# Deeper slot rotation (SLOTS and HFIRST) in the grouped two-layer GNN kernel

A Trainium2 kernel in raw Bass, reviewed for correctness before it was run.

## The reference

~~~python
import numpy as np
import jax
import jax.numpy as jnp
def _softmax(x, axis=-1):
    return jax.nn.softmax(x, axis=axis)
def _gelu(x):
    return jax.nn.gelu(x, approximate=True)
def _silu(x):
    return jax.nn.silu(x)
def _sigmoid(x):
    return jax.nn.sigmoid(x)
def _layernorm(x, axis=-1, eps=1e-05):
    m = jnp.mean(x, axis=axis, keepdims=True)
    v = jnp.var(x, axis=axis, keepdims=True)
    return (x - m) / jnp.sqrt(v + eps)
def _scatter_add(tgt, idx, src, axis=0):
    return tgt.at[idx].add(src)
def _segment_sum(src, seg, n):
    return jax.ops.segment_sum(src, seg, n)
kernel_name = 'mk_gnn_resnorm_d1_gnn_r32_f482c8'
def setup_inputs(seed: int=0):
    np.random.seed(seed)
    _w = jnp.asarray
    def _rec_inputs():
        import jax
        import jax.numpy as jnp
        _gk = jax.random.key(seed)
        x = -0.0001006 + 1 * jax.random.normal(jax.random.fold_in(_gk, 1), (50000, 96), jnp.float32)
        src = jax.random.randint(jax.random.fold_in(_gk, 2), (50000,), 0, 50000, jnp.int32)
        dst = jax.random.randint(jax.random.fold_in(_gk, 3), (50000,), 0, 50000, jnp.int32)
        _o = jnp.argsort(dst, stable=True)
        src = src[_o]
        dst = dst[_o]
        edge_attr_32 = 0.000196303 + 1.00016 * jax.random.normal(jax.random.fold_in(_gk, 11), (50000, 32), jnp.float32)
        return (x, src, dst, edge_attr_32)
    x, src, dst, edge_attr_32 = _rec_inputs()
    def _L0_gnn_setup():
        import jax, jax.numpy as jnp
        import numpy as np
        N, E = (50000, 25000)
        DIN = DOUT = 96
        DE = 32
        def _egnn_conv(x, src, dst, edge_attr, W_msg, W_edge, W_root, b):
            msg = x[src] @ W_msg + edge_attr @ W_edge
            agg = jax.ops.segment_max(msg, dst, num_segments=x.shape[0])
            agg = jnp.where(jnp.isneginf(agg), 0.0, agg)
            return agg + x @ W_root + b
        key = jax.random.key(seed)
        ks = jax.random.split(key, 10)
        rn = lambda k, sh, sc: jax.random.normal(k, sh, jnp.float32) * sc
        return {'X': rn(ks[0], (N, DIN), 1.0), 'edge_index': jax.random.randint(ks[1], (2, E), 0, N, jnp.int32), 'edge_attr': rn(ks[2], (E, DE), 1.0), 'W1_msg': rn(ks[3], (DIN, DOUT), DIN ** (-0.5)), 'W1_edge': rn(ks[4], (DE, DOUT), DE ** (-0.5)), 'W1_root': rn(ks[5], (DIN, DOUT), DIN ** (-0.5)), 'b1': jnp.zeros((DOUT,), jnp.float32), 'W2_msg': rn(ks[6], (DOUT, DOUT), DOUT ** (-0.5)), 'W2_edge': rn(ks[7], (DE, DOUT), DE ** (-0.5)), 'W2_root': rn(ks[8], (DOUT, DOUT), DOUT ** (-0.5)), 'b2': jnp.zeros((DOUT,), jnp.float32)}
    _L0_gnn_all = _L0_gnn_setup()
    _L0_gnn_in = {k: v for k, v in _L0_gnn_all.items() if k in ('W1_msg', 'W1_edge', 'W1_root', 'b1', 'W2_msg', 'W2_edge', 'W2_root', 'b2')}
    del _L0_gnn_all
    return {'x': x, 'src': src, 'dst': dst, 'edge_attr_32': edge_attr_32, 'L0_gnn_W1_msg': _L0_gnn_in['W1_msg'], 'L0_gnn_W1_edge': _L0_gnn_in['W1_edge'], 'L0_gnn_W1_root': _L0_gnn_in['W1_root'], 'L0_gnn_b1': _L0_gnn_in['b1'], 'L0_gnn_W2_msg': _L0_gnn_in['W2_msg'], 'L0_gnn_W2_edge': _L0_gnn_in['W2_edge'], 'L0_gnn_W2_root': _L0_gnn_in['W2_root'], 'L0_gnn_b2': _L0_gnn_in['b2']}
def reference(x, src, dst, edge_attr_32, L0_gnn_W1_msg, L0_gnn_W1_edge, L0_gnn_W1_root, L0_gnn_b1, L0_gnn_W2_msg, L0_gnn_W2_edge, L0_gnn_W2_root, L0_gnn_b2):
    import jax
    import jax.numpy as jnp
    def _L0_gnn_ref(X, edge_index, edge_attr, W1_msg, W1_edge, W1_root, b1, W2_msg, W2_edge, W2_root, b2):
        import jax, jax.numpy as jnp
        import numpy as np
        N, E = (50000, 25000)
        DIN = DOUT = 96
        DE = 32
        def _egnn_conv(x, src, dst, edge_attr, W_msg, W_edge, W_root, b):
            msg = x[src] @ W_msg + edge_attr @ W_edge
            agg = jax.ops.segment_max(msg, dst, num_segments=x.shape[0])
            agg = jnp.where(jnp.isneginf(agg), 0.0, agg)
            return agg + x @ W_root + b
        src, dst = (edge_index[0], edge_index[1])
        c1 = jax.nn.leaky_relu(_egnn_conv(X, src, dst, edge_attr, W1_msg, W1_edge, W1_root, b1))
        c2 = jax.nn.leaky_relu(_egnn_conv(c1, src, dst, edge_attr, W2_msg, W2_edge, W2_root, b2))
        return c2
    edge_index = jnp.stack([src, dst])
    x = _layernorm(x + _L0_gnn_ref(x, edge_index, edge_attr_32, L0_gnn_W1_msg, L0_gnn_W1_edge, L0_gnn_W1_root, L0_gnn_b1, L0_gnn_W2_msg, L0_gnn_W2_edge, L0_gnn_W2_root, L0_gnn_b2), axis=-1)
    return x
_drawn_inputs = setup_inputs
def setup_inputs(seed=0):
    import zlib
    import numpy as np
    out = dict(_drawn_inputs(seed))
    spreads = {'L0_gnn_b1': (0.0, 0.1), 'L0_gnn_b2': (0.0, 0.1)}
    factors = {}
    for name, (base, spread) in spreads.items():
        noise = np.random.default_rng([zlib.crc32(name.encode()), seed]).standard_normal(out[name].shape)
        drawn = base * np.exp(spread * noise) if base else spread * noise
        out[name] = jnp.asarray(drawn.astype(out[name].dtype))
    for name, factor in factors.items():
        out[name] = (out[name] * factor).astype(out[name].dtype)
    return out
~~~

## The kernel before

This version passed the check below.

Parts that the change does not touch are left out, as marked.

~~~python
from contextlib import ExitStack
import concourse.bass as bass
from concourse import mybir
NODES = 50000
EDGES = 50000
D = 96
DE = 32
P = 128
U = 4
GROUP = P * U
GROUPS = -(-NODES // GROUP)
LAST_PARTS = (NODES - (GROUPS - 1) * GROUP) // U
SLOTS = 4
LOOPS = GROUPS // SLOTS
COLS = GROUPS * U
HP = 125
HT = EDGES // HP
HSTEPS = 8
HFIRST = 2
SPLIT = (HFIRST + HT // HSTEPS) // SLOTS
LOOKED1 = GROUPS - 1 - SPLIT * SLOTS + 1
ROWS2 = 2
COLS2 = COLS // ROWS2
SLOPE = 0.01
EPS = 1e-5
BARRED = -3.3895e38
assert EDGES == NODES and HP * HT == EDGES and LAST_PARTS * U + (GROUPS - 1) * GROUP == NODES
assert SPLIT * SLOTS == HFIRST + HT // HSTEPS and LOOKED1 + SPLIT * SLOTS == GROUPS
class Group:
    def __init__(self, i, j, late=False):
        self.i, self.j, self.late = i, j, late
        self.index = i * SLOTS + j
        self.static = isinstance(i, int)
        self.slot = j % SLOTS
        self.pair = j % 2
        self.parts = LAST_PARTS if self.static and self.index == GROUPS - 1 else P
        self.width = self.parts * U
        self.start = self.index * GROUP
        self.round = i + j // SLOTS
        self.pair_round = i * 2 + j // 2
    def back(self, n):
        if self.static and self.index < n:
            return None
        return Group(self.i, self.j - n, self.late)
    def on(self, n):
        if self.static and self.index + n >= GROUPS:
            return None
        return Group(self.i, self.j + n, self.late)
def each_group(eng, body, between=None):
    for j in range(SLOTS):
        body(Group(0, j))
    with eng.Fori(1, SPLIT) as i:
        for j in range(SLOTS):
            body(Group(i, j))
    if between:
        between()
    with eng.Fori(SPLIT, LOOPS) as i:
        for j in range(SLOTS):
            body(Group(i, j, True))
    for j in range(LOOPS * SLOTS, GROUPS):
        body(Group(0, j, True))
def build_gnn(nc, x, src, dst, attr, w1_msg, w1_edge, w1_root, b1, w2_msg, w2_edge, w2_root, b2, out):
    f32, bf16 = mybir.dt.float32, mybir.dt.bfloat16
    i32, i16 = mybir.dt.int32, mybir.dt.int16
    ALU, ACT, AX = mybir.AluOpType, mybir.ActivationFunctionType, mybir.AxisListType
    barred = nc.dram_tensor("barred", (EDGES,), bf16, kind="Internal").ap()
    src_rows = nc.dram_tensor("src_rows", (GROUPS * GROUP,), bf16, kind="Internal").ap()
    maxima = nc.dram_tensor("maxima", (EDGES + P, 2 * D), f32, kind="Internal").ap()
    src_side = nc.dram_tensor("src_side", (GROUPS, P, GROUP), f32, kind="Internal").ap()
    maxima_halves = maxima.rearrange("e (h d) -> (e h) d", h=2)
    def group_rows(array, g):
        return array[bass.ds(g.start, g.width), :].rearrange("(p u) d -> p u d", u=U)
    def side_of(g, first, last):
        return src_side[bass.ds(g.index, 1), first:last, 0:g.width].rearrange("o p c -> (o p) c")
    with ExitStack() as ctx:
        def make(stack):
            def sb(name, shape, dt=f32):
                return stack.enter_context(nc.sbuf_tensor(name, shape, dt))
            def ps(name, shape, dt=f32):
                return stack.enter_context(nc.psum_tensor(name, shape, dt))
            def sem(name):
                return stack.enter_context(nc.semaphore(name))
            return sb, ps, sem
        sb, ps, sem = make(ctx)
        ident = sb("ident", [P, P])
        w1 = sb("w1", [P, D])
        w2 = sb("w2", [P, D])
        root1 = sb("root1", [D, D])
        root2 = sb("root2", [D + 1, D])
        bias1 = sb("bias1", [D, 1])
        node_last = sb("node_last", [P, COLS], i32)
        with ExitStack() as edges:
            sb, ps, sem = make(edges)
            bars = sb("bars", [D, EDGES], bf16)
            src_last = sb("src_last", [P, COLS + U])
            src_col = sb("src_col", [P, COLS])
            iota = sb("iota", [P, COLS], i16)
            row_of = sb("row_of", [P, ROWS2])
            high = sb("high", [P, GROUPS, U], bf16)
            low = sb("low", [P, GROUPS, U], bf16)
            src_row = [sb(f"src_row{n}", [P, GROUP], bf16) for n in range(SLOTS)]
            src_hot = sb("src_hot", [P, ROWS2, GROUP], bf16)
            unused = sb("unused", [P, U, COLS2])
            picked = ps("picked", [P, U, 256])
            src_row_loaded = [sem(f"src_row_loaded{n}") for n in range(SLOTS)]
            src_hot_ready, picked_ready, looked_up = sem("src_hot_ready"), sem("picked_ready"), sem("looked_up")
            def load_src_row(sp, m):
                sp.wait_ge(src_hot_ready, m.index + 1)
                sp.dma_start(src_row[m.slot][:, :], src_rows[bass.ds(m.start, GROUP)].partition_broadcast(P))\
                    .then_inc(src_row_loaded[m.slot], 16)
            def hot_rows(dve, m):
                dve.wait_ge(src_row_loaded[m.slot], (m.round + 1) * 16)
                if not m.static or m.index >= 1:
                    dve.wait_ge(picked_ready, m.index)
                for k in range(ROWS2):
                    last = nc.vector.tensor_scalar(src_hot[:, k, :], src_row[m.slot][:, :], row_of[:, k:k + 1],
                                                   None, ALU.is_equal)
                last.then_inc(src_hot_ready, 1)
            def pick_rows(pe, m):
                pe.wait_ge(src_hot_ready, SLOTS + m.index + 1)
                if not m.static or m.index >= 1:
                    pe.wait_ge(looked_up, m.index)
                for u in range(U):
                    for k in range(ROWS2):
                        for part in (high, low):
                            last = nc.tensor.matmul(picked[:, u, 0:COLS2], src_hot[:, k, u:GROUP:U],
                                                    part[:, k:GROUPS:ROWS2, :], start=(k == 0 and part is high),
                                                    stop=(k == ROWS2 - 1 and part is low))
                last.then_inc(picked_ready, 1)
            def pick_columns(dve, m):
                dve.wait_ge(picked_ready, m.index + 1)
                for u in range(U):
                    last = nc.vector.scalar_tensor_tensor(
                        out=unused[:, u, :], in0=iota[:, 0:COLS2], scalar=src_col[:, bass.ds(m.index * U + u, 1)],
                        in1=picked[:, u, 0:COLS2], op0=ALU.is_equal, op1=ALU.mult,
                        accum_out=src_last[:, bass.ds(m.index * U + u, 1)])
                last.then_inc(looked_up, 1)
            def running_maximum(g, scan, messages):
                prev = g.back(1)
                first = 0.0 if prev is None else scan[prev.pair][:, GROUP - 1:GROUP]
                return nc.vector.tensor_tensor_scan(scan[g.pair][:, 0:g.width], bars[:, bass.ds(g.start, g.width)],
                                                    messages[:, 0:g.width], first, ALU.add, ALU.max)
            with ExitStack() as phase:
                sb, ps, sem = make(phase)
                WIDE = D + DE
                index = [sb(f"index{n}", [P, U], i32) for n in range(SLOTS)]
                item = [sb(f"item{n}", [P, U, WIDE]) for n in range(SLOTS)]
                feat = [sb(f"feat{n}", [P, GROUP]) for n in range(2)]
                scan = [sb(f"scan{n}", [D, GROUP]) for n in range(2)]
                side = [sb(f"side{n}", [D, GROUP]) for n in range(2)]
                rows = [sb(f"rows{n}", [P, U, 2 * D]) for n in range(2)]
                item_t = [ps(f"item_t{n}", [P, GROUP]) for n in range(2)]
                messages = ps("messages", [D, GROUP])
                roots = ps("roots", [D, GROUP])
                rows_t = ps("rows_t", [P, U, D])
                index_loaded = [sem(f"index_loaded{n}") for n in range(SLOTS)]
                attr_loaded = [sem(f"attr_loaded{n}") for n in range(SLOTS)]
                bars_loaded = [sem(f"bars_loaded{n}") for n in range(SLOTS)]
                gathered = [sem(f"gathered{n}") for n in range(SLOTS)]
                transposed, feat_ready = sem("transposed"), sem("feat_ready")
                messages_ready, roots_ready = sem("messages_ready"), sem("roots_ready")
                scanned, side_ready = sem("scanned"), sem("side_ready")
                rows_back, rows_ready = sem("rows_back"), sem("rows_ready")
                rows_stored = [sem(f"rows_stored{n}") for n in range(2)]
                side_stored = [sem(f"side_stored{n}") for n in range(2)]
                pool_step, halves_cleared = sem("pool_step"), sem("halves_cleared")
                dst_i = sb("dst_i", [HP, HT], i32)
                dst_prev = sb("dst_prev", [HP, HT], i32)
                src_i = sb("src_i", [HP, HT], i32)
                src_all = sb("src_all", [P, COLS], i32)
                src_code = sb("src_code", [HP, HT], bf16)
                bar = sb("bar", [HP, HT], bf16)
                code_a = sb("code_a", [HP, HT], i32)
                code_b = sb("code_b", [HP, HT], i32)
                code_c = sb("code_c", [HP, HT], i32)
                part_a = sb("part_a", [P, COLS], i32)
                part_b = sb("part_b", [P, COLS], i32)
                row_code = sb("row_code", [HP, HT], bf16)
                col_code = sb("col_code", [HP, HT])
                iota_rows = sb("iota_rows", [HP, P, HSTEPS], bf16)
                rows_hot = [sb(f"rows_hot{n}", [HP, P, HSTEPS], bf16) for n in range(2)]
                cols_hot = [sb(f"cols_hot{n}", [HP, HSTEPS, COLS], bf16) for n in range(2)]
                before = sb("before", [P, P])
                ones = sb("ones", [P, P])
                zero = sb("zero", [P, 2 * D])
                none_i = sb("none_i", [P, 1], i32)
                none = sb("none", [P, 1])
                none1 = sb("none1", [P, 1])
                counts = sb("counts", [P, GROUPS, U])
                row_sum = sb("row_sum", [P, GROUPS])
                total = sb("total", [P, GROUPS])
                zeros = sb("zeros", [P, GROUPS])
                running = sb("running", [P, GROUPS])
                base = sb("base", [P, GROUPS])
                cum = sb("cum", [P, GROUPS, U])
                filled = sb("filled", [P, GROUPS, U])
                hist = ps("hist", [P, COLS])
                dst_loaded, src_loaded, src_all_loaded = sem("dst_loaded"), sem("src_loaded"), sem("src_all_loaded")
                weights_loaded = sem("weights_loaded")
                bar_ready, bar_stored = sem("bar_ready"), sem("bar_stored")
                code_ready, code_stored = sem("code_ready"), sem("code_stored")
                made, const_ready, ident_ready, step = sem("made"), sem("const_ready"), sem("ident_ready"), sem("step")
                hot_ready, hot_used = sem("hot_ready"), sem("hot_used")
                counted, sums_ready, row_sums = sem("counted"), sem("sums_ready"), sem("row_sums")
                sums_read, zero_stored = sem("sums_read"), sem("zero_stored")
                block = phase.enter_context(nc.Block())
                @block.sync
                def _(sp):
                    def load(g):
                        if g.back(SLOTS):
                            sp.wait_ge(gathered[g.slot], g.round * 64)
                        sp.dma_start(index[g.slot][0:g.parts, :],
                                     src[bass.ds(g.start, g.width)].rearrange("(p u) -> p u", u=U))\
                            .then_inc(index_loaded[g.slot], 16)
                        if g.static and g.index == 0:
                            sp.dma_start(dst_i[:, :], dst.rearrange("(p t) -> p t", t=HT)).then_inc(dst_loaded, 16)
                            sp.dma_start(dst_prev[1:HP, :], dst[HT - 1:EDGES - 1].rearrange("(p t) -> p t", t=HT))\
                                .then_inc(dst_loaded, 16)
                            sp.dma_start(dst_prev[0:1, 1:HT], dst[0:HT - 1].rearrange("(p t) -> p t", p=1))\
# ... lines 220 to 293 left out
                def _(pe):
# ... lines 295 to 328 left out
                    def body(g):
                        arrive(g)
                        if not g.late and g.back(HFIRST + 1):
                            count(g.back(HFIRST + 1))
                        if g.late and not (g.static and g.index == GROUPS - 1):
                            pick_rows(pe, Group(g.i, g.j - SPLIT * SLOTS))
# ... lines 335 to 352 left out
                def _(dve):
# ... lines 354 to 389 left out
                    def body(g):
# ... lines 391 to 394 left out
                        v.tensor_copy(feat[g.pair][:, 0:g.width], item_t[g.pair][:, 0:g.width]).then_inc(feat_ready, 1)
                        if not g.late and g.back(HFIRST):
                            one_hots(g.back(HFIRST))
                        if g.late:
                            m = Group(g.i, g.j - SPLIT * SLOTS)
# ... lines 400 to 815 left out
_INS = ["x", "src", "dst", "edge_attr_32", "L0_gnn_W1_msg", "L0_gnn_W1_edge", "L0_gnn_W1_root", "L0_gnn_b1",
        "L0_gnn_W2_msg", "L0_gnn_W2_edge", "L0_gnn_W2_root", "L0_gnn_b2"]
def kernel(**inputs):
# ... lines 819 to 824 left out
    for name in _INS:
        a = _np.ascontiguousarray(inputs[name])
        arrays[f"in_{name}"] = a
        args.append(nc.dram_tensor(f"in_{name}", a.shape, _mybir.dt.from_np(a.dtype), kind="ExternalInput").ap())
    args.append(nc.dram_tensor("out_0", (NODES, D), _mybir.dt.float32, kind="ExternalOutput").ap())
# ... lines 830 to 832 left out
~~~

## The change

The change doubles the number of rotating per-slot buffers and semaphores for index loads, gathers, edge attributes and source rows from four to eight, so that more DMAs can be in flight ahead of the compute engines. The loops now unroll eight groups per trip. HFIRST moves from 2 to 6 so that the histogram's 50 steps and the lead-in still fill a whole number of trips before the lookup half begins.

~~~diff
--- before.py
+++ after.py
@@ -9,15 +9,15 @@
 U = 4
 GROUP = P * U
 GROUPS = -(-NODES // GROUP)
 LAST_PARTS = (NODES - (GROUPS - 1) * GROUP) // U
-SLOTS = 4
+SLOTS = 8
 LOOPS = GROUPS // SLOTS
 COLS = GROUPS * U
 HP = 125
 HT = EDGES // HP
 HSTEPS = 8
-HFIRST = 2
+HFIRST = 6
 SPLIT = (HFIRST + HT // HSTEPS) // SLOTS
 LOOKED1 = GROUPS - 1 - SPLIT * SLOTS + 1
 ROWS2 = 2
 COLS2 = COLS // ROWS2
~~~

## The check

The check is the build for the chip, then a run in the instruction-level simulator with its race detector on. The run must end, and the outputs must be finite and agree with the reference within bounds. The ways it can end:

A. it passes
B. a data race: two accesses to the same memory (SBUF, PSUM or DRAM) that nothing orders, a PSUM bank conflict among them
C. a semaphore race: a wait that different increments can meet, or an increment or clear that is not ordered with a wait and can change what the wait sees
D. deadlock or hang: instructions wait on each other for ever, whether the build finds the cycle, the simulator stops, or the run times out
E. NaN or inf turns up in an output or on the way
F. wrong values: finite, but they differ from the reference by more than the check allows
G. a read of memory that was never written or still holds another tile's data, or an access out of bounds
H. the build refuses the kernel: no space, an operand or instruction that the hardware rules do not allow, or a check of the builder such as low-precision accumulation
I. the chip stops the program with an error

## The review, before the run

**Loop arithmetic.** GROUPS is 98 and HT // HSTEPS is 50. With SLOTS = 8 and HFIRST = 6, SPLIT is 56 / 8 = 7 and LOOPS is 12. The static tail is groups 96 and 97, and LOOKED1 is 97 - 56 + 1 = 42. Both assertions hold: 7 * 8 == 56 and 42 + 56 == 98. `one_hots(g.back(HFIRST))` runs for groups 6 to 55, which gives steps 0 to 49. `count(g.back(HFIRST + 1))` first runs at static group 7, and loop trips start at index 8, so no negative step is used.

**Slot-indexed buffers.** `self.slot = j % SLOTS` and `self.round = i + j // SLOTS` both follow the constant. The wait `sp.wait_ge(gathered[g.slot], g.round * 64)` still counts the earlier uses of the slot. The lookup group `Group(g.i, g.j - SPLIT * SLOTS)` has an offset of 56, a multiple of 8, so its slot and round are consistent. `pick_rows` offsets `src_hot_ready` symbolically by SLOTS. The initial increments lie in lines not shown, so a literal 4 there is a small residual risk.

**Space.** Each extra slot adds 2048 B of `item`, 1024 B of `src_row` and 16 B of `index` per partition. Four extra slots add about 12.1 KiB. The tensors live in the first phase total about 190,600 B before the change and 202,900 B after. The Trainium skill's SBUF page gives about 208 KiB usable, so this fits even with padding. Per-slot semaphores rise by 20, which brings all the semaphores held in this phase to about 76, under the 256 on the core, of which some are reserved. PSUM is unchanged at eight banks: two `item_t`, two for `picked`, and one each for `messages`, `roots`, `rows_t` and `hist`.

**Pair-indexed buffers: least trust.** `feat`, `scan`, `side`, `rows` and `item_t` still rotate over two. Parity survives because 8 is even, so `self.pair = j % 2` is right. The round of a pair is not:

`self.pair_round = i * 2 + j // 2`

The number of earlier uses of a pair buffer is index // 2, which is i * SLOTS / 2 + j // 2. The literal 2 equals SLOTS / 2 only for SLOTS = 4. It now has to be 4, and the diff does not touch it.

Static groups 0 to 7 and the tail have i = 0 and stay correct. At i = 1, j = 0 the group is 8. Its pair has been used by groups 0, 2, 4 and 6, so the true round is 4 and the computed one is 2. The shortfall is 2 * i and grows to 22 by i = 11.

`rows_stored` and `side_stored` have one semaphore per pair and are the natural users of this round. Their wait sites are in the omitted lines. In the ordinary form, reuse of `rows[0]` or `side[0]` at group 8 should wait for 64 and now waits for 32. That value proves only that the stores of groups 0 and 2 have finished. Group 6 waited for 48 before its own write, so group 4's store is ordered too. Nothing orders the store of group 6 with the new write.

Compute semaphores such as `scanned` or `rows_ready` show that a tile was produced, not that its store DMA has read it. The skill's DMA page makes the full completion count the proof that a transfer has finished. The write of group 8 can therefore hit SBUF that group 6's DMA is still reading.

**Which failure comes first.** A threshold that is too low cannot deadlock. Two stores outstanding on one semaphore could later make a wait ambiguous, but that needs group 8's store, issued after its unordered write. Wrong values would also come after the race. Matmul operands, dtypes and numerics are unchanged.

Chances: A 3%, B 86%, C 4%, D 2%, E 0.5%, F 1.5%, G 1%, H 1.5%, I 0.5%.

Forecast: B

## The result

The version failed with a data race.

~~~text
RaceCondition: Single-core race (core 0)
WRITE(feat0) without proper synchronization with prior op READ(feat0) that updates side_stored0 to 112, but this WRITE only waited on side_stored0 >= 96. The prior op is SDMA packets on HWDGE queue of Activation (qActDynamicHW) engines 0,1,2,3,4,5,6,7,8,9,10,11,12,13,14,15 (#29 on engine 0).
Prior Instruction I-3504 : ACT DMACopy out=[dt.float32@src_side_set+442368:[[512, 32], [1, 512]]] in=[dt.float32@feat0_set+49152:[[512, 32], [1, 512]]] queue=qActDynamicHW mode=Copy oob_is_err=True cce_op=AluOpType.bypass single_packet=False ant_dge_precooked=True  update:S[side_stored0]+=16
Current Instruction I-2172 : DVE TensorCopy wait:S[side_stored0]>=R[DVE_tmp_2169] out=[dt.float32@feat0_set:[[512, 128], [1, 512]]] in=[dt.float32@item_t0_set:[[512, 128], [1, 512]]]  update:S[feat_ready]++1
~~~

## The repair

A later version passed the same check. Against the failing version:

~~~diff
--- before.py
+++ after.py
@@ -31,19 +31,19 @@
         self.i, self.j, self.late = i, j, late
         self.index = i * SLOTS + j
         self.static = isinstance(i, int)
         self.slot = j % SLOTS
         self.pair = j % 2
         self.parts = LAST_PARTS if self.static and self.index == GROUPS - 1 else P
         self.width = self.parts * U
         self.start = self.index * GROUP
         self.round = i + j // SLOTS
-        self.pair_round = i * 2 + j // 2
+        self.pair_round = i * (SLOTS // 2) + j // 2
     def back(self, n):
         if self.static and self.index < n:
             return None
         return Group(self.i, self.j - n, self.late)
     def on(self, n):
         if self.static and self.index + n >= GROUPS:
             return None
         return Group(self.i, self.j + n, self.late)
 def each_group(eng, body, between=None):
~~~

## Why

The faulty line is one that the change left alone:

`self.pair_round = i * 2 + j // 2`

It should count how often a two-deep buffer has been used before this group. That number is index // 2. Since `self.index = i * SLOTS + j`, it equals i * (SLOTS / 2) + j // 2. The literal 2 is right only for SLOTS = 4. With SLOTS = 8 every group in a loop comes out 2 * i rounds too low. Static groups have i = 0 and stay correct.

The tool's message can be decoded from the shapes.

- `src_side` has P * GROUP = 128 * 512 = 65,536 elements per group. The store's destination offset 442,368 is 6 * 65,536 + 96 * 512. The source offset 49,152 is also 96 * 512. The unprotected read is therefore group 6's store of `feat0` partitions 96 to 127.
- Group 6 is the fourth user of pair 0, after groups 0, 2 and 4. Its store takes `side_stored0` to 112, which is 3 * 32 + 16. So each group adds 32, from two DMAs, and this is the first of group 6's two. The lines that issue them are left out, so the 32 is inferred from the number.
- The racing write is a DVE copy into all 128 partitions of `feat0`, the form of `v.tensor_copy(feat[g.pair][:, 0:g.width], item_t[g.pair][:, 0:g.width])`. Its threshold is in a register, as fits a group inside a loop.

The first loop group on pair 0 is group 8 (i = 1, j = 0). Its true round is 4, so it needs 128. The old line gives 2, hence 64, if the wait, whose line is left out, is 32 times the round. Group 6, static with round 3, had already made DVE wait for 96, which covers the stores of groups 0, 2 and 4. DVE then knows of 96 and the read finishes at 112, so nothing orders the two.

One point stays open. The message says the write "only waited on side_stored0 >= 96". That fits group 8 if the detector credits DVE with its strongest wait so far. It also fits group 10 (i = 1, j = 2), whose register would hold 96 directly where 160 is needed. The print does not name the trip. The fault is the same either way, since group 10 also falls short by two rounds.

The repair is one line:

`self.pair_round = i * (SLOTS // 2) + j // 2`

With SLOTS = 8 this is 4 * i + j // 2, which equals index // 2 for every group, including those built by `back` and `on`, because floor division handles negative j. On the same reading group 8 now waits for 128 and group 10 for 160, so the last earlier store of the pair has landed before the buffer is overwritten. This cures the race: the wait now asks for the completion it always stood for. At SLOTS = 4 the expression is unchanged, which agrees with the earlier version's pass.

SLOTS = 8 and HFIRST = 6 remain in the version that passed, so the deeper rotation itself, its space and the histogram lead-in were not at fault.

Other users of `pair_round` lie in lines left out. `rows_stored` also has one semaphore per pair and may have been short in the same way, but no run shows it.

## On a chip

The fault could do harm on a chip: DVE may overwrite `feat0` while group 6's store is still reading it, so `src_side` could receive bytes of a later group. This rests on the Trainium skill's "DMA: Bandwidth & Descriptors", where only the full completion count proves that a transfer has finished. Whether the engines' timing would let the overlap happen in practice is not shown.

## The review in hindsight

The forecast was right. The step that decided it was comparing the literal with the constant: "The literal 2 equals SLOTS / 2 only for SLOTS = 4." From there it worked out group 8's true round of 4 against the computed 2, and named group 6's store as the access left unordered. It also saw that the static group 6's own wait still covers group 4's store; in the real units that wait is 96, which is the number in the message if the write is group 8's.

Two details differ from the run. The review assumed 16 per use, "should wait for 64 and now waits for 32". The run's 112 implies 32 per group, so for `side_stored` the figures are 128 and 64. It named `rows[0]` or `side[0]` as the buffer hit, whereas the run reports `feat0`, which the review had listed among the tensors that rotate over two. The store and wait lines that would settle both are left out above, and neither detail touches the argument.

## What to carry to other kernels

When an unroll or slot constant changes, search for literals that were silently derived from it, above all in the expressions that feed semaphore thresholds. For each rotating buffer, compare the computed round with the true number of earlier uses at the first loop trip with i > 0, since unrolled groups with i = 0 can hide a wrong multiplier. Check buffers of every depth: here the eight-deep rotation followed the constant and the two-deep one did not.
